# A change to a kernel

A Trainium2 kernel in raw Bass. Each change is traced through the code before it is run; then its result is given, and at the end why.

## The inputs

The reference program's inputs, by name, type and shape:

~~~text
L0_attn_x: float32 [1, 4096, 256]
L0_attn_w_in: float32 [512, 256]
L0_attn_b_in: float32 [512]
L0_attn_A: float32 [256, 64]
L0_attn_Bm: float32 [256, 64]
L0_attn_Cm: float32 [256, 64]
L0_attn_Dv: float32 [256]
L0_attn_w_out: float32 [256, 256]
L0_attn_b_out: float32 [256]
L0_attn_g_norm: float32 [256]
L0_ffn_wg: float32 [256, 8]
L0_ffn_w1: float32 [8, 256, 1024]
L0_ffn_b1: float32 [8, 1024]
L0_ffn_w2: float32 [8, 1024, 256]
L0_ffn_b2: float32 [8, 256]
L1_attn_Wq_down: float32 [256, 1024]
L1_attn_Wk_down: float32 [256, 1024]
L1_attn_Wv_down: float32 [256, 1024]
L1_attn_Wq_up_c: float32 [64, 8]
L1_attn_Wq_up_e: float32 [64, 8]
L1_attn_Wk_up_c: float32 [64, 8]
L1_attn_Wk_up_e: float32 [64, 8]
L1_attn_Wv_up: float32 [64, 16]
L1_attn_Wc: float32 [256, 256]
L1_ffn_input_ids: int32 [2, 128]
L1_ffn_gate_w: float32 [16, 256]
L1_ffn_gate_b: float32 [16]
L1_ffn_w13: float32 [16, 256, 256]
L1_ffn_w2: float32 [16, 256, 128]
L1_ffn_w13_s: float32 [256, 256]
L1_ffn_w2_s: float32 [256, 128]
~~~

## The kernel

This version passes the check below. Parts that the changes do not touch are left out, as marked.

~~~python
from contextlib import ExitStack
import concourse.bass as bass
from concourse import mybir
P = 128
ACT = mybir.ActivationFunctionType
ALU = mybir.AluOpType
AX = mybir.AxisListType
F32 = mybir.dt.float32
BF16 = mybir.dt.bfloat16
U32 = mybir.dt.uint32
F32R = mybir.dt.float32r
T = 4096
D = 256
DH = D // P
TS = 2
TP = T // TS
NS = 64
# ... lines 18 to 29 stand in the diff
CAP = K_MOE * ((T + E_MOE - 1) // E_MOE)
SLOTS = E_MOE * CAP
RMS_EPS = 1e-6
LN_EPS = 1e-5
HIGH, LOW = 0, 1
SPLIT = ((HIGH, HIGH), (LOW, HIGH), (HIGH, LOW))
class Parts:
    pass
class Steps:
    def __init__(self, sem, base=0):
        self.sem, self.base, self.n = sem, base, 0
    def link(self, eng, ins):
        self.n += 1
        ins.then_inc(self.sem, 1)
        eng.wait_ge(self.sem, self.base + self.n)
def project_in(nc, k, a):
    with ExitStack() as ctx:
        sb, sem = k.sbuf(ctx), k.stage_sem
        xT = sb("xsT", [P, DH, TP])
        sq = sb("xsq", [P, 2, DH, CH])
        rms = sb("rms", [P, 2, CH])
        sig = sb("gate_sig", [P, 2, CH])
# ... lines 52 to 69 stand in the diff
                sp.dma_start(xT[:, :, c * CH:(c + 1) * CH],
                             a["xs_T"].rearrange("(h p) t -> p h t", p=P)[:, :, c * CH:(c + 1) * CH]).then_inc(x_in[c], 16)
                if c == 0:
                    sp.dma_start(g[:, :], a["g_norm"].rearrange("(h p) -> p h", p=P),
                                 allow_slow_non_contiguous=True).then_inc(gb_in, 16)
# ... lines 75 to 109 stand in the diff
                dve.wait_ge(x_in[c], 16)
                if c >= 2:
                    dve.wait_ge(meansq, c - 1)
                dve.tensor_tensor(sq[:, c % 2, :, :], xT[:, :, cols], xT[:, :, cols], ALU.mult).then_inc(squares, 1)
            for c in range(NC):
                cols = slice(c * CH, (c + 1) * CH)
                dve.wait_ge(root, c + 1)
                dve.reciprocal(rms[:, c % 2, :], rms[:, c % 2, :]).then_inc(inv_ready, 1)
                dve.wait_ge(inv_ready, c + 1)
# ... lines 119 to 135 stand in the diff
            pe.wait_ge(const_ready, 5)
            for c in range(NC):
                pe.wait_ge(squares, c + 1)
                for h in range(DH):
# ... lines 140 to 165 stand in the diff
            for c in range(NC):
                act.wait_ge(meansq, c + 1)
# ... lines 168 to 334 stand in the diff
        block = loc.enter_context(nc.Block())
        @block.sync
        def _(sp):
            sp.dma_start(k.xpT[:, :, WARM:WARM + TP], a["x_proj"].rearrange("(h p) t -> p h t", p=P)).then_inc(back, 16)
            sp.wait_ge(back, 16)
def scan_steps(nc, k, a):
    U = 8
    with ExitStack() as ctx:
        sb, sem = k.sbuf(ctx), k.stage_sem
        h = sb("seq_h", [P, 2, DH, NS])
        ha = sb("seq_ha", [P, 2, DH, NS])
        u = sb("seq_u", [P, 2, DH, NS])
        junk = sb("seq_junk", [P, NS])
        xs = sb("seq_x", [P, DH, U])
        ys = sb("seq_y", [P, DH, U])
        zeroed, x_slab, ha_ready, u_ready, h_ready, y_ready, y_saved = (sem("seq_" + n) for n in (
            "zeroed", "x_slab", "ha_ready", "u_ready", "h_ready", "y_ready", "y_saved"))
        block = ctx.enter_context(nc.Block())
# ... lines 353 to 385 left out
        def _(act):
            with act.Fori(0, TP // U) as i:
                for t in range(U):
                    act.wait_ge(u_ready, i * U + t + 1)
                    act.activation(h[:, t % 2, :, :], u[:, t % 2, :, :], ACT.Tanh).then_inc(h_ready, 1)
# ... lines 391 to 395 left out
LNG = 4
class Norm:
# ... lines 398 to 402 left out
        added, aggregated, _, _, _ = k.ln_sems
# ... lines 404 to 409 left out
    def root(self, act, g):
        k = self.k
        _, aggregated, root, _, _ = k.ln_sems
        act.wait_ge(aggregated, NT // LNG * self.turn + g + 1)
        act.activation(k.rstd[:, g * LNG:(g + 1) * LNG], k.moments[:, g * LNG:(g + 1) * LNG, 1], ACT.Sqrt,
                       bias=k.eps[:, 1:2]).then_inc(root, 1)
    def apply(self, dve, g):
        k = self.k
        _, _, root, inv, normed = k.ln_sems
# ... lines 419 to 421 left out
        for n in range(g * LNG, (g + 1) * LNG):
            last = dve.tensor_scalar(k.stream[:, n, :], k.stream[:, n, :], k.moments[:, n, 0:1], k.rstd[:, n:n + 1],
                                     ALU.subtract, ALU.mult)
        last.then_inc(normed, 1)
    def wait(self, eng, g):
        eng.wait_ge(self.k.ln_sems[4], NT // LNG * self.turn + g + 1)
NG_LN = NT // LNG
def project_out(nc, k, a, fold):
    norm = Norm(k)
    assert CH == LNG * P
    with ExitStack() as ctx:
        sb, sem = k.sbuf(ctx), k.stage_sem
        w = sb("w_out_sb", [P, DH, D])
        bo = sb("b_out_sb", [P, D])
        wg = sb("wg_sb", [P, DH, E_MOE])
# ... lines 437 to 466 stand in the diff
        def _(dve):
            NC = TP // CH
            for c in range(NC):
                cols = slice(c * CH, (c + 1) * CH)
                for h in range(DH):
                    dve.tensor_tensor(k.gateT[:, h, cols], k.xpT[:, h, WARM + c * CH:WARM + (c + 1) * CH],
                                      k.gateT[:, h, cols], ALU.mult).then_inc(z_ready, 1)
            for i in range(NPAIR):
                if i * 2 % LNG == 0:
                    dve.wait_ge(biased, i * 2 // LNG + 1)
                dve.wait_ge(projected, i + 1)
                pair = k.stream[:, 2 * i:2 * i + 2, :]
                dve.tensor_tensor(pair, pair, ps[:, i % 4, 0:D].unsqueeze(1).to_broadcast([P, 2, D]), ALU.add).then_inc(added, 1)
# ... lines 480 to 550 left out
        block = loc.enter_context(nc.Block())
        @block.gpsimd
        def _(pool):
            pool.iota(iota_i[:, :], pattern=[[1, 16]], base=0, channel_multiplier=0).then_inc(made, 1)
            pool.memset(k.before[:, :], 1.0).then_inc(tri, 1)
            pool.wait_ge(tri, 1)
            pool.affine_select(out=k.before[:, :], in_=k.before[:, :], compare_op=ALU.is_ge, fill=0.0,
                               base=-1, pattern=[[1, P]], channel_multiplier=-1).then_inc(tri, 1)
        @block.vector
        def _(dve):
            dve.wait_ge(made, 1)
            dve.tensor_copy(k.iota[:, :], iota_i[:, :]).then_inc(made, 1)
def route_tokens(nc, k, a, fold):
    with ExitStack() as ctx:
        sb, sem = k.sbuf(ctx), k.stage_sem
# ... lines 566 to 574 left out
        slot = sb("route_slot", [P, K_MOE, NT])
# ... lines 576 to 579 left out
        ps = k.psum
        block = ctx.enter_context(nc.Block())
        @block.sync
        def _(sp):
            fold["store"](sp)
        @block.gpsimd
        def _(pool):
            fold["lows"](pool)
        @block.tensor
        def _(pe):
            fold["tensor"](pe)
            pe.wait_ge(step, 4)
            pe.matmul(ps[:, 6, 0:2 * P], k.before[:, :], pairs[:, :, :, :], start=True, stop=True)
            pe.matmul(ps[:, 5, 0:2 * P], k.ones[:, :], pairs[:, :, :, :], start=True, stop=True).then_inc(prefixed, 1)
        @block.scalar
        def _(act):
            fold["scalar"](act)
            act.wait_ge(gap, 1)
            act.activation(k.gate[:, 1, :], k.gate[:, 0, :], ACT.Exp).then_inc(es, 1)
# ... lines 599 to 653 left out
def experts(nc, k, a):
    ST = CAP // P
    HT = HID // P
    G = CH // P
# ... lines 658 to 661 left out
        sb, sem = k.sbuf(ctx), k.stage_sem
# ... lines 663 to 671 left out
        b1 = sb("b1_sb", [P, E_MOE, HT])
        b2 = sb("b2_sb", [P, E_MOE, D])
        b1e = sb("b1_now", [P, HT])
        b_in, b1_ready, x_in, w1_in, w2_in, w1_high, w1_low, w2_high, w2_low = (sem("moe_" + n) for n in (
            "biases", "b1_ready", "x_in", "w1_in", "w2_in", "w1_high", "w1_low", "w2_high", "w2_low"))
        turned, x_high, x_low, hidden, relued, hid_high, hid_low, summed, saved, y_out, y_free = (sem("moe_" + n) for n in (
            "turned", "x_high", "x_low", "hidden", "relued", "hid_high", "hid_low", "summed", "saved", "y_out", "y_free"))
        ps = k.psum
        block = ctx.enter_context(nc.Block())
# ... lines 681 to 690 left out
            def load_x(e):
                sp.dma_start(xe[:, :, :], a["inbox"][bass.ds(e * CAP, CAP), :].rearrange("(s p) d -> p s d", p=P)).then_inc(x_in, 16)
# ... lines 693 to 830 left out
LAT = 64
NCH = T // CH
QT = CH // P
# ... lines 834 to 838 left out
    sb, sem = k.sbuf(ctx), k.sem
# ... lines 840 to 845 left out
    zeroed, down_in, up_in, folded, copied, turned, high, low = (sem("fold_" + n) for n in (
        "zeroed", "down_in", "up_in", "folded", "copied", "turned", "high", "low"))
    def load(sp):
        for w, src in enumerate((a["wq_down_T"], a["wk_down_T"], a["wv_down_T"])):
# ... lines 850 to 899 left out
def combine_and_project(nc, k, a):
    R = 12
    XR = 3
    NU = NCH * 2
    TURN, QKV = 2, 5
    PLAIN, ROT = 0, 1
    norm = Norm(k)
    with ExitStack() as ctx:
        sb, sem = k.sbuf(ctx), k.stage_sem
        xT = sb("x2_T", [P, 2, DH, XR * CH], F32R)
# ... lines 910 to 914 left out
        parts = sb("qk_split", [P, 2, 2, 2, CH], F32R)
        fetched = [sem(f"fetched{r}") for r in range(R)]
        first, added, turned, x_high, x_low = (sem("combine_" + n) for n in ("first", "added", "turned", "high", "low"))
# ... lines 918 to 920 left out
        projected, high, low = ([sem(f"qkv_{n}{r}") for r in (PLAIN, ROT)] for n in ("projected", "high", "low"))
        v_ones = sem("qkv_v_ones")
        stored = [[sem(f"qkv_stored{r}{b}") for b in (0, 1)] for r in (PLAIN, ROT)]
        ps = k.psum
        def columns(part, i):
            at = i % (2 * XR) * 2 * P
            return xT[:, part, :, at:at + 2 * P].rearrange("c h (p j) -> c h j p", j=2)
        def turn_bank(h):
            return ps[:, 7, h * 2 * P:(h + 1) * 2 * P].rearrange("c (j p) -> c j p", j=2)
        def bank(m, r, rot=0):
# ... lines 931 to 935 left out
        block = ctx.enter_context(nc.Block())
# ... lines 937 to 988 left out
            def project(out, weights, column, w, cols):
                for n, (wp, xp) in enumerate(SPLIT):
                    for h in range(DH):
                        last = pe.matmul(out, weights[:, wp, w, h, column:column + P], xT[:, xp, h, cols],
                                         start=(n == 0 and h == 0), stop=(n == 2 and h == DH - 1))
                return last
# ... lines 995 to 1077 left out
            def add(n, c):
                if c == 0:
                    dve.wait_ge(fetched[n % R], 32 * (n // R + 1))
                else:
                    dve.wait_ge(first, n + 1)
                dve.scalar_tensor_tensor(k.stream[:, n, :], got[:, n % R, c, :], k.gate[:, c, n:n + 1], k.stream[:, n, :],
                                         ALU.mult, ALU.add).then_inc(added if c else first, 1)
# ... lines 1085 to 1129 left out
MIDDLE = ((0, 7), (1, 6), (2, 5), (3, 4))
RISING = ((0, 1), (2, 3), (4, 5), (6, 7))
NPH = NH // 2
NSEG = NPH * len(MIDDLE)
SEGMENTS = RISING + (NPH - 2) * MIDDLE + RISING[::-1]
# ... lines 1135 to 1138 left out
S_BANKS = WIDE_S * RING_S
RING_ST = 7 - S_BANKS
# ... lines 1141 to 1145 left out
    rows = [(n, x, i, m) for n in range(NSEG) for x, qc in enumerate(SEGMENTS[n])
            for i in range(QT * qc, QT * qc + QT) for m in range(qc + 1)]
# ... lines 1148 to 1157 left out
    units, rows = attention_units()
# ... lines 1159 to 1163 left out
    pe, half, act, dve = 0, [0, 0], 0, 0
# ... lines 1165 to 1171 left out
        half[j] = begin + 30 + 0.42 * columns + (110 if diag else 0)
# ... lines 1173 to 1232 left out
        start, _, kind, x = min((c for c in can if c[0] <= soonest + SOON), key=lambda c: c[1])
# ... lines 1234 to 1268 left out
    units, rows = attention_units()
    plan_pe, plan_act, plan_dve, _ = attention_plan()
# ... lines 1271 to 1288 left out
        sb, sem = k.sbuf(ctx), k.stage_sem
# ... lines 1290 to 1303 left out
        consts, cleared, ones_in = (sem("at_" + n) for n in ("consts", "cleared", "ones_in"))
# ... lines 1305 to 1311 left out
        ps = k.psum
        block = ctx.enter_context(nc.Block())
# ... lines 1314 to 1551 left out
        sb, sem = k.sbuf(ctx), k.stage_sem
        wc = sb("wc_sb", [P, DH, D])
        loaded, projected, added = (sem("pa_" + n) for n in ("loaded", "projected", "added"))
        x_turned, high, low = (sem("x3_" + n) for n in ("turned", "high", "low"))
        ps = k.psum
        block = ctx.enter_context(nc.Block())
        @block.sync
        def _(sp):
            sp.dma_start(wc[:, :, :], a["wc"].rearrange("(h p) e -> p h e", p=P)).then_inc(loaded, 16)
# ... lines 1561 to 1585 left out
        def _(act):
            def turn(g):
                for i in range(g * PAIRS_LN, (g + 1) * PAIRS_LN):
                    act.wait_ge(x_turned, i + 1)
                    act.activation(xT[:, HIGH, :, i * 2 * P:(i + 1) * 2 * P],
                                   ps[:, 2 + i % 2, :].rearrange("c (h t) -> c h t", h=DH), ACT.Copy).then_inc(high, 1)
            for n in range(NT):
                if n % LNG == 2 and n // LNG >= 1:
                    norm.root(act, n // LNG - 1)
                if n % LNG == 3 and n // LNG >= 2:
                    turn(n // LNG - 2)
            norm.root(act, NG_LN - 1)
            turn(NG_LN - 2)
            turn(NG_LN - 1)
# ... lines 1600 to 1628 left out
        sb, sem = k.sbuf(ctx), k.stage_sem
# ... lines 1630 to 1642 left out
        loaded, logits, scored, step = (sem("we_" + n) for n in ("loaded", "logits", "scored", "step"))
        ps = k.psum
        block = ctx.enter_context(nc.Block())
        @block.sync
        def _(sp):
            sp.dma_start(wg[:, :, :], a["gate_w_T"].rearrange("(h p) e -> p h e", p=P)).then_inc(loaded, 16)
            sp.dma_start(gb[:, :], a["gate_b"].partition_broadcast(P)).then_inc(loaded, 16)
# ... lines 1650 to 1665 left out
        def _(act):
            act.wait_ge(loaded, 32)
            act.activation(wg_part[:, HIGH, :, :], wg[:, :, :], ACT.Copy).then_inc(w_split, 1)
            for c in range(NCH):
                act.wait_ge(l_chunk, c + 1)
                act.activation(logits_T[:, c * CH:(c + 1) * CH], ps[0:NE, c % 4, :], ACT.Copy).then_inc(l_copied, 1)
            act.wait_ge(logits, 1)
            act.activation(scores[:, :, :], ps[:, 4, :].rearrange("p (n e) -> p n e", e=NE), ACT.Sigmoid).then_inc(scored, 1)
# ... lines 1674 to 1700 left out
def swiglu_experts(nc, k, a, xT, out):
# ... lines 1702 to 1704 left out
    with ExitStack() as ctx:
        sb, sem = k.sbuf(ctx), k.stage_sem
        w_raw = k.attnT[:, 0, 0:WCOLS + D]
        w_part = sb("w_part", [P, 2, 2, WCOLS + D], F32R)
        sig = sb("sig", [P, 2, CH])
# ... lines 1710 to 1712 left out
        w_in, w_high, w_low, stored = (sem("sw_" + n) for n in ("w_in", "w_high", "w_low", "stored"))
        up_done, sig_done, t_done, full, high, low, down_done, added = (sem("sw_" + n) for n in (
            "up", "sig", "t", "full", "high", "low", "down", "added"))
        ps = k.psum
        block = ctx.enter_context(nc.Block())
# ... lines 1718 to 1772 left out
        def _(act):
# ... lines 1774 to 1777 left out
            def sigmoid(e, b, c):
# ... lines 1779 to 1787 left out
            def first():
# ... lines 1789 to 1803 left out
        def _(pool):
            def weights(e, b):
                pool.wait_ge(w_high, e + 1)
                pool.tensor_tensor(w_part[:, b, LOW, :], w_raw[:, :], w_part[:, b, HIGH, :].bitcast(F32), ALU.subtract).then_inc(w_low, 1)
            pool.sem_inc(w_low, 1)
            weights(0, 0)
            with pool.Fori(0, NE // 2) as i:
                weights(2 * i + 1, 1)
                weights(2 * i + 2, 0)
        @block.vector
        def _(dve):
# ... lines 1815 to 1828 left out
            def first():
# ... lines 1830 to 1850 left out
def build_program(nc, a, out):
    with ExitStack() as ctx:
        k = Parts()
        k.passing = []
        def stage_sem(name):
            k.passing.append(nc.alloc_semaphore(name=name))
            return k.passing[-1]
        k.stage_sem = stage_sem
        k.sem = lambda name: nc.alloc_semaphore(name=name)
        k.sbuf = lambda c: (lambda name, shape, dt=F32: c.enter_context(nc.sbuf_tensor(name, shape, dt)))
        sb = k.sbuf(ctx)
        k.psum = ctx.enter_context(nc.psum_tensor("psum", [P, 8, CH], F32))
        k.stream = sb("stream", [P, NT, D])
        k.ident = sb("ident", [P, P])
        k.ones = sb("ones", [P, P])
        k.zeros = sb("zeros", [P, D])
        k.eps = sb("eps", [P, 2])
        k.stats = sb("stats", [P, NT, 6])
        k.moments = sb("moments", [P, NT, 2])
        k.rstd = sb("rstd", [P, NT])
# ... lines 1871 to 1877 stand in the diff
        k.gate = sb("gate", [P, K_MOE, NT])
        k.take = sb("take", [P, K_MOE, NT], U32)
# ... lines 1880 to 1886 left out
def build_attention(nc, k, a, out):
    with ExitStack() as ctx:
        sb = k.sbuf(ctx)
# ... lines 1890 to 1894 left out
        with ExitStack() as inner:
            si = k.sbuf(inner)
# ... lines 1897 to 1901 left out
        xT = sb("x3_T", [P, 2, DH, T], F32R)
        project_attention(nc, k, a, xT)
        free_semaphores(nc, k)
        k.comb = sb("comb", [P, NEX, NT])
        weigh_experts(nc, k, a, xT)
        swiglu_experts(nc, k, a, xT, out)
def build_scan(nc, k, a):
    with ExitStack() as scan:
        ss = k.sbuf(scan)
        k.xpT, k.gateT = ss("xpT", [P, DH, XW]), ss("gateT", [P, DH, TP])
# ... lines 1912 to 1919 stand in the diff
            reload_x(nc, k, a)
# ... lines 1921 to 1924 left out
        with ExitStack() as routing:
            a["fold_parts"] = nc.dram_tensor("fold_parts", [P, 2 * 3 * DH * D], F32).ap()
            a["rot_parts"] = nc.dram_tensor("rot_parts", [P, 2 * 2 * DH * P], F32).ap()
# ... lines 1928 to 1966 left out
    for name, (shape, dt) in SCRATCH.items():
# ... lines 1968 to 1972 left out
~~~

## The check

Each version is built for the chip and then run in the instruction-level simulator with its race detector on. The run must end, and the outputs must be finite and agree with the reference within bounds. A version can fail by a data race, a semaphore race, a deadlock, NaN or inf, wrong values, a read of memory that it has not written, or a refusal by the build. The simulator fills memory that was never written with NaN and refuses most reads of bytes that still belong to an earlier tile.

## Change 1, to the kernel above

~~~diff
--- before.py
+++ after.py
@@ -18,12 +18,16 @@
 NT = T // P
 NPAIR = TP // P
 CH = 512
-CHUNKS = 8
+CHUNKS = 16
 LEN = TP // CHUNKS
 WARM = 20
-BL = 12
-RING_X = 4
-XW = WARM + TP + LEN - BL + 2 * BL
+XW = WARM + TP + LEN
+BX = 4
+BY = 16
+JR, RR = 16, 8
+SEGMENTS = ((0, 8), (8, 32), (32, (WARM + LEN) // BX))
+SEG_ORDER = (0, 2, 1)
+HELD = 32
 E_MOE = 8
 K_MOE = 2
 HID = 1024
@@ -52,18 +56,33 @@
         w = sb("w_in_sb", [P, DH, 2 * D])
         g = sb("g_norm_sb", [P, DH])
         b = sb("b_in_sb", [P, 2 * DH])
-        w_in, gb_in = sem("w_in_in"), sem("gb_in")
+        cm = sb("cm_sb", [P, DH, NS])
+        bexp = sb("b_spread_out", [P, 2, 2, DH, DH, NS], F32R)
+        w_in, gb_in, ab_in = sem("w_in_in"), sem("gb_in"), sem("ab_in")
         x_in = [sem(f"xsT_in{c}") for c in range(TP // CH)]
         const_ready, squares, meansq, root, scaled = (sem(n) for n in (
             "ones_ready", "squares_ready", "meansq_ready", "root_ready", "scaled_ready"))
         inv_ready, projected, drained, sigmoid, gated = (sem(n) for n in (
             "inv_rms_ready", "xz_ready", "xz_drained", "gate_sigmoid", "gate_done"))
-        cm = sb("cm_sb", [P, DH, NS])
-        ab_in, csum, copied, a_copied = (sem(n) for n in ("ab_in", "csum_ready", "csum_copied", "a_copied"))
-        diag = k.stream[:, :, :].rearrange("p n c -> p (n c)").rearrange("p (s q) -> p s q", s=NS)
+        cleared, b_zero, b_high, b_low, b_saved = (sem(n) for n in (
+            "x_rows_cleared", "b_rows_zero", "b_high", "b_low", "b_rows_saved"))
+        summed, copied, y_zero, x_high, x_low = (sem(n) for n in (
+            "csum_ready", "csum_copied", "y_weights_zero", "x_high", "x_low"))
         NC = TP // CH
+        NX = DH * NC
         ps = k.psum
         block = ctx.enter_context(nc.Block())
+        held = k.stream[:, :, :].rearrange("p n c -> p (n c)").rearrange("p (b q h e) -> p b q h e", q=2, h=DH, e=BX * CHUNKS)
+        late = sq[:, :, :, :].rearrange("p i h c -> p (i h c)").rearrange("p (b q h e) -> p b q h e", q=2, h=DH, e=BX * CHUNKS)
+        def x_parts(i):
+            b0, b1 = SEGMENTS[i]
+            return held[:, b0:b1] if b1 <= HELD else late[:, 0:b1 - b0]
+        def x_part(i, part, h):
+            return x_parts(i)[:, :, part, h, :].rearrange("p b (t c) -> p b t c", c=CHUNKS)
+        def x_steps(i, h):
+            b0, b1 = SEGMENTS[i]
+            over = k.xpT[:, h, b0 * BX:b0 * BX + TP].rearrange("p (c l) -> p c l", l=LEN)[:, :, 0:(b1 - b0) * BX]
+            return over.rearrange("p c (b t) -> p b t c", t=BX)
         @block.sync
         def _(sp):
             for c in range(NC):
@@ -75,35 +94,46 @@
                     sp.dma_start(b[:, :], a["b_in"].rearrange("(e p) -> p e", p=P),
                                  allow_slow_non_contiguous=True).then_inc(gb_in, 16)
                     sp.dma_start(w[:, :, :], a["w_in_T"].rearrange("(h p) e -> p h e", p=P)).then_inc(w_in, 16)
-            for dst, src in ((k.A, a["A"]), (k.B, a["Bm"]), (cm, a["Cm"])):
+            for dst, src in ((k.B, a["Bm"]), (k.A, a["A"]), (cm, a["Cm"])):
                 sp.dma_start(dst[:, :, :], src.rearrange("(h p) s -> p h s", p=P)).then_inc(ab_in, 16)
             sp.dma_start(k.Dv[:, :], a["Dv"].rearrange("(h p) -> p h", p=P), allow_slow_non_contiguous=True).then_inc(ab_in, 16)
-            sp.wait_ge(k.zeros_ready, 1)
-            for e in range(8):
-                sp.dma_start(a["inbox"][e * 1024:(e + 1) * 1024, :].rearrange("(s p) c -> p s c", p=P),
-                             k.zeros[:, :].unsqueeze(1).to_broadcast([P, 8, D])).then_inc(k.inbox_zeroed, 16)
-            sp.wait_ge(drained, DH * NC)
+            sp.wait_ge(b_low, DH)
+            sp.dma_start(a["b_rows"], bexp[:, :, :, :, :, :].rearrange("p u q h g s -> p (u q h g s)").bitcast(F32)).then_inc(b_saved, 16)
+            sp.wait_ge(b_saved, 16)
+            for j in range(JR):
+                sp.dma_start(k.Bw[RR * j:RR * j + RR, :, :].bitcast(F32),
+                             a["b_rows"].rearrange("(m j) (r e) -> j r m e", j=JR, r=RR)[j]).then_inc(k.b_in, 16)
+            sp.wait_ge(x_low, DH)
+            for u in range(2):
+                save_x(sp, k, a, 0, u, x_parts(0))
+            sp.wait_ge(cleared, 2)
+            sp.wait_ge(k.rows_saved[0], 32)
+            for blk in range(2):
+                load_x_rows(sp, k, a, blk)
+            for n, i in enumerate(SEG_ORDER[1:]):
+                sp.wait_ge(x_low, DH * (n + 2))
+                for u in range(2):
+                    save_x(sp, k, a, i, u, x_parts(i))
             sp.dma_start(a["x_proj"].rearrange("(h p) t -> p h t", p=P), k.xpT[:, :, WARM:WARM + TP]).then_inc(k.x_saved, 16)
             sp.wait_ge(ab_in, 64)
+            sp.wait_ge(k.rows_saved[len(SEGMENTS) - 1], 32)
         @block.gpsimd
         def _(pool):
             pool.memset(k.ident[:, :], 0.0).then_inc(const_ready, 1)
             pool.memset(k.ones[:, :], 1.0).then_inc(const_ready, 1)
             pool.memset(k.eps[:, 0:1], RMS_EPS).then_inc(const_ready, 1)
             pool.memset(k.eps[:, 1:2], LN_EPS).then_inc(const_ready, 1)
-            pool.memset(k.zeros[:, :], 0.0).then_inc(k.zeros_ready, 1)
             pool.wait_ge(const_ready, 4)
             pool.affine_select(out=k.ident[:, :], in_=k.ident[:, :], compare_op=ALU.not_equal, fill=1.0,
                                base=0, pattern=[[-1, P]], channel_multiplier=1).then_inc(const_ready, 1)
-            pool.wait_ge(const_ready, 5)
-            pool.wait_ge(copied, 1)
-            for s in range(0, NS, 16):
-                pool.tensor_tensor(diag[:, s:s + 16, :], k.ident[:, :].unsqueeze(1).to_broadcast([P, 16, P]),
-                                   k.csum[:, 0, s:s + 16].unsqueeze(2).to_broadcast([P, 16, P]), ALU.mult).then_inc(k.diags, 1)
+            pool.memset(bexp[:, :, :, :, :, :].bitcast(F32), 0.0).then_inc(b_zero, 1)
+            for i in range(2):
+                pool.memset(k.X[:, i, :, :, :].bitcast(F32), 0.0).then_inc(cleared, 1)
+            pool.memset(k.Wy[:, :, :], 0.0).then_inc(y_zero, 1)
+            pool.memset(k.zeros[:, :], 0.0).then_inc(k.zeros_ready, 1)
         @block.vector
         def _(dve):
-            dve.memset(k.xpT[:, :, 0:WARM], 0.0)
-            dve.memset(k.xpT[:, :, WARM + TP:], 0.0)
+            dve.memset(k.xpT[:, :, 0:WARM], 0.0).then_inc(drained, 1)
             dve.wait_ge(gb_in, 32)
             for c in range(NC):
                 cols = slice(c * CH, (c + 1) * CH)
@@ -119,17 +149,31 @@
                 for h in range(DH):
                     dve.scalar_tensor_tensor(xT[:, h, cols], xT[:, h, cols], g[:, h:h + 1], rms[:, c % 2, :],
                                              ALU.mult, ALU.mult).then_inc(scaled, 1)
-                if c == NC - 1:
-                    dve.wait_ge(csum, 1)
-                    dve.tensor_copy(k.csum[:, 0, :], ps[:, 1, 0:NS]).then_inc(copied, 1)
-                    dve.tensor_copy(k.csum[:, 1, :], ps[:, 1, 0:NS]).then_inc(copied, 1)
-                    dve.tensor_copy(ps[:, 0, 0:DH * NS].rearrange("p (h s) -> p h s", h=DH), k.A[:, :, :]).then_inc(a_copied, 1)
+                if c == 0:
+                    dve.wait_ge(b_high, DH)
+                    for h in range(DH):
+                        dve.tensor_tensor(bexp[:, LOW, :, h, h, :], k.B[:, h, :].unsqueeze(1).to_broadcast([P, 2, NS]),
+                                          bexp[:, HIGH, :, h, h, :].bitcast(F32), ALU.subtract).then_inc(b_low, 1)
+            dve.wait_ge(meansq, NC)
+            for n, i in enumerate(SEG_ORDER):
+                for h in range(DH):
+                    dve.wait_ge(x_high, DH * n + h + 1)
+                    dve.tensor_tensor(x_part(i, LOW, h).bitcast(F32R), x_steps(i, h), x_part(i, HIGH, h), ALU.subtract).then_inc(x_low, 1)
+            dve.wait_ge(summed, 1)
+            dve.tensor_copy(k.A2[:, :], ps[:, 0, 0:P]).then_inc(copied, 1)
+            dve.tensor_copy(k.csum[:, 0, :], ps[:, 2, 0:NS]).then_inc(copied, 1)
+            dve.tensor_copy(k.csum[:, 1, :], ps[:, 2, 0:NS]).then_inc(copied, 1)
+            dve.wait_ge(y_zero, 1)
+            for h in range(DH):
+                rows = slice(h * NS, (h + 1) * NS)
+                spots = k.Wy[rows, :, :].rearrange("p t m -> p (t m)")[:, h:h + (BY - 1) * (2 * BY + DH) + 1:2 * BY + DH]
+                dve.tensor_copy(spots, ps[rows, 1, 0:1].to_broadcast([NS, BY])).then_inc(copied, 1)
             for c in range(NC):
                 cols = slice(c * CH, (c + 1) * CH)
                 for h in range(DH):
                     n = c * DH + h
                     dve.wait_ge(sigmoid, n + 1)
-                    dve.scalar_tensor_tensor(k.gateT[:, h, cols], ps[:, 4 + n % 2, :], b[:, DH + h:DH + h + 1],
+                    dve.scalar_tensor_tensor(k.gateT[:, h, cols], ps[:, 4 + n % 4, :], b[:, DH + h:DH + h + 1],
                                              sig[:, n % 2, :], ALU.add, ALU.mult).then_inc(gated, 1)
         @block.tensor
         def _(pe):
@@ -140,26 +184,35 @@
                     last = pe.matmul(ps[:, c, :], k.ones[:, :], sq[:, c % 2, h, :], start=(h == 0), stop=(h == DH - 1))
                 last.then_inc(meansq, 1)
             pe.wait_ge(w_in, 16)
+            def project(e, c, bank):
+                for h in range(DH):
+                    last = pe.matmul(ps[:, bank, :], w[:, h, e * P:(e + 1) * P], xT[:, h, c * CH:(c + 1) * CH],
+                                     start=(h == 0), stop=(h == DH - 1))
+                last.then_inc(projected, 1)
             for c in range(NC):
-                if c == 1:
-                    pe.wait_ge(ab_in, 64)
-                    pe.wait_ge(root, NC)
-                    for h in range(DH):
-                        last = pe.matmul(ps[:, 1, 0:NS], k.ones[:, :], cm[:, h, :], start=(h == 0), stop=(h == DH - 1))
-                    last.then_inc(csum, 1)
-                cols = slice(c * CH, (c + 1) * CH)
                 pe.wait_ge(scaled, DH * (c + 1))
-                for e in range(2 * DH):
-                    bank = 6 + e if e < DH else 4 + (e - DH)
-                    if c >= 1:
-                        if e < DH:
-                            pe.wait_ge(drained, DH * (c - 1) + e + 1)
-                        else:
-                            pe.wait_ge(gated, DH * (c - 1) + e - DH + 1)
-                    for h in range(DH):
-                        last = pe.matmul(ps[:, bank, :], w[:, h, e * P:(e + 1) * P], xT[:, h, cols],
-                                         start=(h == 0), stop=(h == DH - 1))
-                    last.then_inc(projected, 1)
+                for e in range(DH):
+                    n = c * DH + e
+                    if n >= 4:
+                        pe.wait_ge(drained, 1 + n - 3)
+                    project(e, c, 4 + n % 4)
+            pe.wait_ge(ab_in, 64)
+            pe.wait_ge(root, NC)
+            pe.transpose(ps[:, 0, 0:P], k.A[:, :, :].rearrange("p h s -> p (h s)"), k.ident[:, :])
+            for h in range(DH):
+                pe.matmul(ps[:, 2, 0:NS], k.ones[:, :], cm[:, h, :], start=(h == 0), stop=(h == DH - 1))
+            for rows in (slice(0, NS), slice(NS, P)):
+                for h in range(DH):
+                    last = pe.matmul(ps[rows, 1, 0:1], cm[:, h, :], k.ones[:, 0:1], start=(h == 0), stop=(h == DH - 1))
+            last.then_inc(summed, 1)
+            for c in range(NC):
+                for e in range(DH):
+                    n = c * DH + e
+                    if n < 4:
+                        pe.wait_ge(drained, 1 + NX - 4 + n + 1)
+                    else:
+                        pe.wait_ge(gated, n - 3)
+                    project(DH + e, c, 4 + n % 4)
         @block.scalar
         def _(act):
             act.wait_ge(const_ready, 5)
@@ -168,167 +221,186 @@
                 if c >= 2:
                     act.wait_ge(scaled, DH * (c - 1))
                 act.activation(rms[:, c % 2, :], ps[:, c, :], ACT.Sqrt, bias=k.eps[:, 0:1], scale=1.0 / D).then_inc(root, 1)
-            for c in range(NC):
-                cols = slice(c * CH, (c + 1) * CH)
-                for e in range(2 * DH):
-                    act.wait_ge(projected, 2 * DH * c + e + 1)
-                    if e < DH:
-                        act.activation(k.xpT[:, e, WARM + c * CH:WARM + (c + 1) * CH], ps[:, 6 + e, :], ACT.Identity, bias=b[:, e:e + 1]).then_inc(drained, 1)
-                    else:
-                        n = c * DH + e - DH
-                        if n >= 2:
-                            act.wait_ge(gated, n - 1)
-                        act.activation(sig[:, n % 2, :], ps[:, 4 + n % 2, :], ACT.Sigmoid, bias=b[:, e:e + 1]).then_inc(sigmoid, 1)
+            act.wait_ge(ab_in, 16)
+            act.wait_ge(b_zero, 1)
+            for h in range(DH):
+                act.activation(bexp[:, HIGH, :, h, h, :], k.B[:, h, :].unsqueeze(1).to_broadcast([P, 2, NS]), ACT.Copy).then_inc(b_high, 1)
+            for n in range(NX):
+                c, e = n // DH, n % DH
+                act.wait_ge(projected, n + 1)
+                act.activation(k.xpT[:, e, WARM + c * CH:WARM + (c + 1) * CH], ps[:, 4 + n % 4, :], ACT.Identity, bias=b[:, e:e + 1]).then_inc(drained, 1)
+            act.wait_ge(drained, 1 + NX)
+            act.wait_ge(meansq, NC)
+            for i in SEG_ORDER:
+                for h in range(DH):
+                    act.activation(x_part(i, HIGH, h).bitcast(F32R), x_steps(i, h), ACT.Copy).then_inc(x_high, 1)
+            for n in range(NX):
+                e = n % DH
+                act.wait_ge(projected, NX + n + 1)
+                if n >= 2:
+                    act.wait_ge(gated, n - 1)
+                act.activation(sig[:, n % 2, :], ps[:, 4 + n % 4, :], ACT.Sigmoid, bias=b[:, DH + e:DH + e + 1]).then_inc(sigmoid, 1)
+def save_x(eng, k, a, i, u, parts):
+    b0, b1 = SEGMENTS[i]
+    rows = 2 * DH * BX * CHUNKS
+    eng.dma_start(a["x_rows"][b0:b1, :, u * rows:(u + 1) * rows].rearrange("b p e -> p b e"),
+                  parts.rearrange("p b q h e -> p b (q h e)")).then_inc(k.rows_saved[i], 16)
+def load_x_rows(sp, k, a, blk):
+    for j in range(JR):
+        sp.dma_start(k.X[RR * j:RR * j + RR, blk % 2, :, j, :].bitcast(F32),
+                     a["x_rows"][blk].rearrange("(m j) (r e) -> j r m e", j=JR, r=RR)[j]).then_inc(k.rows_in[blk % 2], 16)
 def scan_chunks(nc, k, a):
-    GW = CHUNKS * NS
-    NB = (WARM + LEN) // BL
-    B0 = WARM // BL
-    T0 = WARM % BL
-    NLOOP = 5
-    CUT = 48
-    GROUPS = ((slice(0, 1), slice(0, CUT)), (slice(1, 2), slice(0, CUT)), (slice(0, 2), slice(CUT, NS)))
-    NG = len(GROUPS)
+    STEPS = WARM + LEN
+    NBX = STEPS // BX
+    NBY = LEN // BY
+    G = 4
+    GD = P // G
+    GW = GD * CHUNKS
+    POOL_D = 88
+    RING = 3
     with ExitStack() as ctx:
         sb, sem = k.sbuf(ctx), k.stage_sem
-        hist = sb("h_hist", [P, 2, BL, DH, GW])
-        diag = k.stream[:, :, :].rearrange("p n c -> p (n c)").rearrange("p (s q) -> p s q", s=NS)
-        xb = sb("x_times_b", [P, RING_X, DH, GW])
-        xs = sb("x_slab", [P, 2, DH, CHUNKS, BL])
-        warm = sb("warm_end", [P, DH, GW])
-        diff = sb("seam_diff", [P, DH, NS, CHUNKS - 1])
+        hist = sb("h_ring", [P, RING, P, CHUNKS])
+        ha = sb("h_times_a", [P, P, CHUNKS])
+        warm = sb("warm_end", [P, P, CHUNKS])
+        yT = sb("y_turned", [P, CHUNKS, 2 * BY])
         count = sb("seam_count", [P, 1])
-        xs_ready, xb_ready, ha_ready, u_ready, h_ready, y_done, y_taken, h_zero, warm_kept = (
-            sem("ch_" + n) for n in ("xs", "xb", "ha", "u", "h", "y_done", "y_taken", "h_zero", "warm"))
+        xb_ready, pool_ha, dve_ha, u_ready, h_ready, y_step, y_turned, y_taken, warm_kept = (
+            sem("ch_" + n) for n in ("xb", "pool_ha", "dve_ha", "u", "h", "y_step", "y_turned", "y_taken", "warm"))
         compared, counted, summed, told = (sem("ch_" + n) for n in ("compared", "counted", "summed", "told"))
+        k.x_in = [sem(f"po_x_in{g}") for g in range(NG_LN)]
         ps = k.psum
-        ha, A = ps[:, 3:5, :], ps[:, 0, 0:DH * NS].rearrange("p (h s) -> p h s", h=DH)
+        pool_parts = [(32 * g, min(32 * g + 32, POOL_D)) for g in range(G) if 32 * g < POOL_D]
+        NPP = len(pool_parts)
         block = ctx.enter_context(nc.Block())
-        def part(tile, i):
-            halves, states = GROUPS[i]
-            return tile.rearrange("p h (s c) -> p h s c", s=NS)[:, halves, states, :]
-        def over_chunks(tile, i):
-            halves, states = GROUPS[i]
-            shape = [P, halves.stop - halves.start, states.stop - states.start, CHUNKS]
-            return tile[:, halves, states].unsqueeze(3).to_broadcast(shape)
-        def u(i):
-            if i < DH:
-                return ps[:, 5 + i, 0:CUT * CHUNKS].rearrange("p (h s c) -> p h s c", h=1, c=CHUNKS)
-            return ps[:, 7, 0:DH * (NS - CUT) * CHUNKS].rearrange("p (h s c) -> p h s c", h=DH, c=CHUNKS)
+        def u(g):
+            return ps[:, 4 + g, :].rearrange("p (d c) -> p d c", c=CHUNKS)
+        def state(t, d0, d1):
+            return hist[:, t % RING, d0:d1, :]
+        @block.sync
+        def _(sp):
+            loaded = 0
+            for blk in range(2, NBX):
+                for i, (b0, b1) in enumerate(SEGMENTS):
+                    if b0 == blk and i:
+                        sp.wait_ge(k.rows_saved[i], 32)
+                sp.wait_ge(xb_ready, G * BX * (blk - 1))
+                load_x_rows(sp, k, a, blk)
+                if blk >= 12 and loaded < NG_LN:
+                    for i in range(1, len(SEGMENTS)):
+                        if loaded == 0:
+                            sp.wait_ge(k.rows_saved[i], 32)
+                    rows = slice(loaded * LNG // 2, (loaded + 1) * LNG // 2)
+                    sp.dma_start(k.stream[:, :, :].rearrange("p (i j) c -> p i (j c)", j=2)[:, rows, :],
+                                 a["x"].rearrange("(i p j) c -> p i (j c)", p=P, j=2)[:, rows, :]).then_inc(k.x_in[loaded], 16)
+                    if loaded == 0:
+                        sp.wait_ge(k.zeros_ready, 1)
+                    sp.dma_start(a["inbox"][loaded * 1024:(loaded + 1) * 1024, :].rearrange("(s p) c -> p s c", p=P),
+                                 k.zeros[:, :].unsqueeze(1).to_broadcast([P, 8, D])).then_inc(k.inbox_zeroed, 16)
+                    loaded += 1
+        @block.tensor
+        def _(pe):
+            def products(t):
+                blk, tl = t // BX, t % BX
+                if tl == 0:
+                    pe.wait_ge(k.rows_in[blk % 2], 16 * JR * (blk // 2 + 1))
+                for g in range(G):
+                    if t:
+                        pe.wait_ge(h_ready, G * (t - 1) + g + 1)
+                    for m in (2 * g, 2 * g + 1):
+                        half = (m % 2) * JR * CHUNKS
+                        last = pe.matmul(ps[:, 4 + g, half:half + JR * CHUNKS], k.Bw[:, m, :],
+                                         k.X[:, blk % 2, m, :, tl * CHUNKS:(tl + 1) * CHUNKS], start=True, stop=True)
+                    last.then_inc(xb_ready, 1)
+            def outputs(t):
+                n = t - WARM
+                by, tl = n // BY, n % BY
+                if tl == 0 and by >= 2:
+                    pe.wait_ge(y_turned, by - 1)
+                pe.wait_ge(h_ready, G * (t + 1))
+                for g in range(G):
+                    last = pe.matmul(ps[GD * g:GD * (g + 1), 1 + by % 2, :], k.Wy[:, tl, :],
+                                     state(t, GD * g, GD * (g + 1)).rearrange("p d c -> p (d c)"), start=(tl == 0), stop=(tl == BY - 1))
+                last.then_inc(y_step, 1)
+            pe.wait_ge(k.b_in, 16 * JR)
+            for t in range(STEPS + 1):
+                if t < STEPS:
+                    products(t)
+                if t - 1 >= WARM:
+                    outputs(t - 1)
+            pe.wait_ge(counted, 1)
+            pe.matmul(ps[:, 4, 0:1], k.ones[:, :], count[:, :], start=True, stop=True).then_inc(summed, 1)
+        @block.gpsimd
+        def _(pool):
+            for t in range(1, STEPS):
+                for g, (d0, d1) in enumerate(pool_parts):
+                    pool.wait_ge(h_ready, G * (t - 1) + g + 1)
+                    pool.tensor_tensor(ha[:, d0:d1, :], state(t - 1, d0, d1),
+                                       k.A2[:, d0:d1].unsqueeze(2).to_broadcast([P, d1 - d0, CHUNKS]), ALU.mult).then_inc(pool_ha, 1)
         @block.vector
         def _(dve):
-            dve.memset(hist[:, 1, BL - 1, :, :], 0.0).then_inc(h_zero, 1)
-            def columns(B):
-                return k.xpT[:, :, bass.ds(B * BL, TP)].rearrange("p h (c l) -> p h c l", l=LEN)[:, :, :, 0:BL]
-            def steps(B, slot):
-                for t in range(BL):
-                    prev = hist[:, slot, t - 1] if t else hist[:, 1 - slot, BL - 1]
-                    for i in range(NG):
-                        n = NG * BL * B + NG * t + i
-                        if isinstance(n, int) and n < NG:
-                            dve.wait_ge(h_zero, 1)
-                        else:
-                            dve.wait_ge(h_ready, n - NG + 1)
-                        dve.tensor_tensor(part(ha, i), part(prev, i), over_chunks(A, i), ALU.mult).then_inc(ha_ready, 1)
-                    for i in range(NG):
-                        n = NG * BL * B + NG * t + i
-                        dve.wait_ge(xb_ready, n + 1)
-                        dve.wait_ge(ha_ready, n + 1)
-                        dve.tensor_tensor(u(i), part(ha, i), part(xb[:, t % RING_X], i), ALU.add).then_inc(u_ready, 1)
-            def take_y(B, bank, first=0):
-                dve.wait_ge(y_done, B - B0 + 1)
-                cols = columns(B)
-                for h in range(DH):
-                    y = ps[:, 1 + bank, 0:BL * DH * CHUNKS].rearrange("p (t h c) -> p h c t", t=BL, h=DH)[:, h, :, first:]
-                    last = dve.scalar_tensor_tensor(cols[:, h, :, first:], cols[:, h, :, first:], k.Dv[:, h:h + 1], y, ALU.mult, ALU.add)
-                last.then_inc(y_taken, 1)
-            for B in range(NLOOP):
-                steps(B, B % 2)
-                if B > B0:
-                    if B == B0 + 1:
+            def decay(t):
+                dve.wait_ge(h_ready, G * t)
+                dve.tensor_tensor(ha[:, POOL_D:P, :], state(t - 1, POOL_D, P),
+                                  ps[:, 0, POOL_D:P].unsqueeze(2).to_broadcast([P, P - POOL_D, CHUNKS]), ALU.mult).then_inc(dve_ha, 1)
+            def add(t, g):
+                dve.wait_ge(xb_ready, G * t + g + 1)
+                if g < NPP:
+                    dve.wait_ge(pool_ha, NPP * (t - 1) + g + 1)
+                if GD * (g + 1) > POOL_D:
+                    dve.wait_ge(dve_ha, t)
+                dve.tensor_tensor(u(g), u(g), ha[:, GD * g:GD * (g + 1), :], ALU.add).then_inc(u_ready, 1)
+            def turn_y(by):
+                dve.wait_ge(y_step, BY * (by + 1))
+                if by:
+                    dve.wait_ge(y_taken, by)
+                dve.transpose(yT[:, :, :], ps[:, 1 + by % 2, :].rearrange("p (d c) -> p c d", c=CHUNKS)).then_inc(y_turned, 1)
+            def take_y(by, h):
+                dve.wait_ge(y_turned, by + 1)
+                cols = k.xpT[:, h, WARM:WARM + TP].rearrange("p (c l) -> p c l", l=LEN)[:, :, by * BY:(by + 1) * BY]
+                y = yT[:, :, :].rearrange("p c (t h) -> p c t h", h=DH)[:, :, :, h]
+                last = dve.scalar_tensor_tensor(cols, cols, k.Dv[:, h:h + 1], y, ALU.mult, ALU.add)
+                if h == DH - 1:
+                    last.then_inc(y_taken, 1)
+            for t in range(1, STEPS):
+                by, tl = (t - WARM) // BY - 1, (t - WARM) % BY
+                add(t, 0)
+                add(t, 1)
+                decay(t)
+                add(t, 2)
+                add(t, 3)
+                if by >= 0 and tl == 2:
+                    turn_y(by)
+                elif by >= 0 and tl in (4, 6):
+                    if by == 0:
                         dve.wait_ge(k.x_saved, 16)
-                    take_y(B - 1, (B - 1) % 2, T0 if B == B0 + 1 else 0)
-            with dve.Fori(0, (NB - NLOOP) // 2) as i:
-                for j in range(2):
-                    steps(2 * i + NLOOP + j, (NLOOP + j) % 2)
-                    take_y(2 * i + NLOOP + j - 1, (NLOOP + j - 1) % 2)
-            dve.wait_ge(h_ready, NG * (WARM + LEN))
-            dve.wait_ge(warm_kept, NG)
-            for g in range(DH):
-                last = dve.tensor_tensor(diff[:, g, :, :], warm[:, g, :].rearrange("p (s c) -> p s c", s=NS)[:, :, 1:],
-                                         hist[:, (NB - 1) % 2, BL - 1, g, :].rearrange("p (s c) -> p s c", s=NS)[:, :, 0:CHUNKS - 1], ALU.not_equal)
-            last.then_inc(compared, 1)
+                    take_y(by, (tl - 4) // 2)
+            dve.wait_ge(h_ready, G * STEPS)
+            dve.wait_ge(warm_kept, G)
+            diff = ha[:, :, :].rearrange("p d c -> p (d c)")[:, 0:P * (CHUNKS - 1)]
+            dve.tensor_tensor(diff.rearrange("p (d c) -> p d c", c=CHUNKS - 1), warm[:, :, 1:], state(STEPS - 1, 0, P)[:, :, 0:CHUNKS - 1],
+                              ALU.not_equal).then_inc(compared, 1)
+            turn_y(NBY - 1)
             dve.wait_ge(compared, 1)
-            dve.tensor_reduce(count[:, :], diff[:, :, :, :].rearrange("p h s c -> p (h s c)"), AX.X, ALU.add).then_inc(counted, 1)
-            take_y(NB - 1, (NB - 1) % 2)
+            dve.tensor_reduce(count[:, :], diff, AX.X, ALU.add).then_inc(counted, 1)
+            for h in range(DH):
+                take_y(NBY - 1, h)
             dve.wait_ge(summed, 1)
-            dve.tensor_copy(k.bad[:, :], ps[:, 7, 0:1]).then_inc(told, 1)
+            dve.tensor_copy(k.bad[:, :], ps[:, 4, 0:1]).then_inc(told, 1)
             dve.wait_ge(told, 1)
-        @block.gpsimd
-        def _(pool):
-            def products(B, slot):
-                pool.wait_ge(xs_ready, B + 1)
-                for t in range(BL):
-                    for i in range(NG):
-                        n = NG * BL * B + NG * t + i
-                        if not isinstance(n, int) or n >= NG * RING_X:
-                            pool.wait_ge(u_ready, n - NG * RING_X + 1)
-                        halves, states = GROUPS[i]
-                        out = part(xb[:, t % RING_X], i).rearrange("p h s c -> p h c s")
-                        shape = list(out.shape)
-                        x = xs[:, slot, halves, :, t].unsqueeze(3).to_broadcast(shape)
-                        b = k.B[:, halves, states].unsqueeze(2).to_broadcast(shape)
-                        pool.tensor_tensor(out, x, b, ALU.mult).then_inc(xb_ready, 1)
-            for B in range(3):
-                products(B, B % 2)
-            with pool.Fori(0, (NB - 3) // 2) as i:
-                for j in range(2):
-                    products(2 * i + 3 + j, (3 + j) % 2)
         @block.scalar
         def _(act):
-            def slab(B, slot):
-                src = k.xpT[:, :, bass.ds(B * BL, TP)].rearrange("p h (c l) -> p h c l", l=LEN)[:, :, :, 0:BL]
-                if not isinstance(B, int) or B >= 2:
-                    act.wait_ge(xb_ready, NG * BL * (B - 1))
-                act.activation(xs[:, slot, :, :, :], src, ACT.Copy).then_inc(xs_ready, 1)
-            def steps(B, slot):
-                for t in range(BL):
-                    if t == BL // 2 and not (isinstance(B, int) and B == NB - 1):
-                        slab(B + 1, 1 - slot)
-                    for i in range(NG):
-                        n = NG * BL * B + NG * t + i
-                        act.wait_ge(u_ready, n + 1)
-                        if isinstance(B, int) and B * BL + t == WARM - 1:
-                            act.activation(part(warm, i), u(i), ACT.Tanh).then_inc(warm_kept, 1)
-                        act.activation(part(hist[:, slot, t], i), u(i), ACT.Tanh).then_inc(h_ready, 1)
-            slab(0, 0)
-            for B in range(NLOOP):
-                if B >= B0 + 2:
-                    act.wait_ge(y_done, B - B0 - 1)
-                steps(B, B % 2)
-            with act.Fori(0, (NB - NLOOP) // 2) as i:
-                for j in range(2):
-                    act.wait_ge(y_done, 2 * i + NLOOP + j - B0 - 1)
-                    steps(2 * i + NLOOP + j, (NLOOP + j) % 2)
-        @block.tensor
-        def _(pe):
-            pe.wait_ge(k.diags, 4)
-            def outputs(B, j):
-                pe.wait_ge(h_ready, NG * BL * (B + 1))
-                for s in range(NS):
-                    last = pe.matmul(ps[:, 1 + j, 0:BL * DH * CHUNKS], diag[:, s, :],
-                                     hist[:, j, :, :, :].rearrange("p t h (s c) -> p (t h) s c", s=NS)[:, :, s, :],
-                                     start=(s == 0), stop=(s == NS - 1))
-                last.then_inc(y_done, 1)
-            for B in range(B0, NLOOP):
-                if B >= B0 + 2:
-                    pe.wait_ge(y_taken, B - B0 - 1)
-                outputs(B, B % 2)
-            with pe.Fori(0, (NB - NLOOP) // 2) as i:
-                for j in range(2):
-                    pe.wait_ge(y_taken, 2 * i + NLOOP + j - B0 - 1)
-                    outputs(2 * i + NLOOP + j, (NLOOP + j) % 2)
-            pe.wait_ge(counted, 1)
-            pe.matmul(ps[:, 7, 0:1], k.ones[:, :], count[:, :], start=True, stop=True).then_inc(summed, 1)
+            for t in range(STEPS):
+                if t - RING >= WARM:
+                    act.wait_ge(y_step, t - RING - WARM + 1)
+                for g in range(G):
+                    if t:
+                        act.wait_ge(u_ready, G * (t - 1) + g + 1)
+                    else:
+                        act.wait_ge(xb_ready, g + 1)
+                    if t == WARM - 1:
+                        act.activation(warm[:, GD * g:GD * (g + 1), :], u(g), ACT.Tanh).then_inc(warm_kept, 1)
+                    act.activation(state(t, GD * g, GD * (g + 1)), u(g), ACT.Tanh).then_inc(h_ready, 1)
 def reload_x(nc, k, a):
     with ExitStack() as loc:
         back = k.sem("x_back")
@@ -437,30 +509,21 @@
         xt = sb("route_xT", [P, 2, DH, CH])
         logits_T = sb("route_logits_T", [E_MOE, T])
         loaded, bo_in, biased, wg_in, z_ready, projected, added = (sem("po_" + n) for n in ("loaded", "bo_in", "biased", "wg_in", "z", "proj", "added"))
-        x_in = [sem(f"po_x_in{g}") for g in range(NG_LN)]
         turned, copied, l_done, l_copied, scored = (sem("route_" + n) for n in ("turned", "copied", "l_done", "l_copied", "scored"))
         ps = k.psum
         block = ctx.enter_context(nc.Block())
         @block.sync
         def _(sp):
-            def load_x(g):
-                rows = slice(g * LNG // 2, (g + 1) * LNG // 2)
-                sp.dma_start(k.stream[:, :, :].rearrange("p (i j) c -> p i (j c)", j=2)[:, rows, :],
-                             a["x"].rearrange("(i p j) c -> p i (j c)", p=P, j=2)[:, rows, :]).then_inc(x_in[g], 16)
             sp.dma_start(w[:, :, :], a["w_out_T"].rearrange("(h p) e -> p h e", p=P)).then_inc(loaded, 16)
             sp.dma_start(bo[:, :], a["b_out"].partition_broadcast(P)).then_inc(bo_in, 16)
-            load_x(0)
-            load_x(1)
             sp.dma_start(wg[:, :, :], a["wg"].rearrange("(h p) e -> p h e", p=P)).then_inc(wg_in, 16)
-            for g in range(2, NG_LN):
-                load_x(g)
             fold["load"](sp)
         @block.gpsimd
         def _(pool):
             fold["zeros"](pool)
             pool.wait_ge(bo_in, 16)
             for g in range(NG_LN):
-                pool.wait_ge(x_in[g], 16)
+                pool.wait_ge(k.x_in[g], 16)
                 tiles = k.stream[:, g * LNG:(g + 1) * LNG, :]
                 pool.tensor_tensor(tiles, tiles, bo[:, :].unsqueeze(1).to_broadcast([P, LNG, D]), ALU.add).then_inc(biased, 1)
         @block.vector
@@ -1871,7 +1934,6 @@
         k.ln_sems = [k.sem("ln_" + n) for n in ("stats", "aggregated", "root", "inv", "normed")]
         k.ln_turn = 0
         k.x_saved = k.sem("x_saved")
-        k.diags = k.sem("diags")
         k.zeros_ready, k.inbox_zeroed = k.sem("zeros_ready"), k.sem("inbox_zeroed")
         k.iota = sb("iota", [P, 16])
         k.before = sb("before", [P, P])
@@ -1912,8 +1974,19 @@
         k.Dv = ss("Dv_sb", [P, DH])
         k.bad = ss("bad", [P, 1], mybir.dt.int32)
         k.A, k.B, k.csum = (ss(n, [P, DH, NS]) for n in ("A_sb", "B_sb", "csum_sb"))
-        project_in(nc, k, a)
-        scan_chunks(nc, k, a)
+        k.rows_saved = [k.stage_sem(f"x_rows_saved{i}") for i in range(len(SEGMENTS))]
+        k.rows_in = [k.stage_sem(f"x_rows_in{i}") for i in range(2)]
+        k.b_in = k.stage_sem("b_rows_in")
+        a["x_rows"] = nc.dram_tensor("x_rows", [(WARM + LEN) // BX, P, RR * BX * CHUNKS], F32).ap()
+        a["b_rows"] = nc.dram_tensor("b_rows", [P, RR * P], F32).ap()
+        with ExitStack() as inner:
+            si = k.sbuf(inner)
+            k.X = si("x_spread", [P, 2, P // JR, JR, BX * CHUNKS], F32R)
+            k.Bw = si("b_spread", [P, P // JR, P], F32R)
+            k.A2 = si("a_turned", [P, P])
+            k.Wy = si("y_weights", [P, BY, 2 * BY])
+            project_in(nc, k, a)
+            scan_chunks(nc, k, a)
         seams = nc.values_load(k.bad[0:1, 0:1], min_val=0, max_val=P * D * NS)
         with nc.If(seams > 0):
             nc.all_engine_barrier()
~~~

### Trace

1. The diff, hunk by hunk.
 - Constants: CHUNKS 16, so LEN = 2048/16 = 128; XW = 20+2048+128 = 2196; SEGMENTS (0,8), (8,32), (32,37); BX 4, BY 16, JR 16, RR 8.
 - project_in tiles: `cm` moved; new `bexp`; new semaphores; `held` over k.stream; `late` over `sq`.
 - project_in sync: B loads first; `b_rows` and `x_rows` go through DRAM; the inbox zeroing leaves.
 - project_in gpsimd: diag products leave; memsets of bexp, k.X, k.Wy arrive, and that of k.zeros moves to the end.
 - project_in vector: b_low at c == 0, x_low parts, the copies of A2, csum and Wy, gate banks 4..7.
 - project_in tensor: x projections first, then transpose and sums, then gates.
 - project_in scalar: root loop kept, then b_high, drains, x_high, sigmoids.
 - scan_chunks is rewritten: X and Bw matmuls into banks 4..7, y in banks 1 and 2, ring of 3.
 - project_out: x loads move to the scan as k.x_in. build: k.diags goes, new inner tiles and DRAM tensors arrive.

2. Shapes of the views. k.stream holds 32·256 = 8192 elements; `held` uses 2·2·64 = 256 per block, so 32 blocks. `late`: sq has 2·2·512 = 2048 elements, 8 blocks, of which 5 are used. x_steps for i = 2 slices columns 128 to 2176, within 2196, and its last read column is 128+15·128+19 = 2067, the last column of WARM+TP. The tail memset that was removed is therefore not missed.

3. DRAM rows. save_x writes 256 elements per u, two of them, against x_rows' 512. load_x_rows views 128 partitions as (m=8, j=16) and 512 as (r=8, e=64), destination `k.X[8j:8j+8, blk%2, :, j, :]` = [8, 8, 64]. Bw: 1024 = 8·128, with r = (u q h) and e = (g s). Both agree. The SBUF partitions come from dim 0.

4. Space. In KiB per partition, approximately: stream 32, gateT 16, xpT 17.2, X 64, Bw 4, A2 0.5, Wy 2, xsT 16, sq 8, rms 4, sig 4, w 4, bexp 4, and small tiles of a few KiB: about 180, below the roughly 208 usable. The scan drops the project_in tiles for 24+8+8+2. No refusal shows.

5. Operand legality. Does the tensor engine write legal outputs? `ps[rows, 1, 0:1]` starts at partition 0 or 64, and `ps[GD*g:GD*(g+1), ...]` at 0, 32, 64, 96 with 32 columns of Wy: legal column tiles. `add` reads one PSUM and one SBUF tensor, and `decay` has hist in SBUF with A in bank 0, so at most one PSUM input each. GpSimd `ha` products read hist and k.A2, both SBUF. The transpose handles 32 columns per chunk in 32×32 blocks. Nothing refused here.

6. project_in vector and scalar, traced together. NC = 2048/512 = 4, DH = 2. The vector's scaling loop, per c: `dve.wait_ge(root, c + 1)`, reciprocal, two multiplies each `.then_inc(scaled, 1)`, and now, inside the same loop, `if c == 0: dve.wait_ge(b_high, DH)`. Scalar: `for c in range(NC)` waits `meansq`, then `if c >= 2: act.wait_ge(scaled, DH * (c - 1))`, then Sqrt into rms with root. Only after that loop, at outer indentation, come `act.wait_ge(ab_in, 16)`, `act.wait_ge(b_zero, 1)` and the activations that raise `b_high`.
 Question: can the scalar queue leave its root loop before the vector gets past c = 0?
 - Scalar c = 0, 1: no scaled wait; root = 2.
 - Vector c = 0: scaled = 2, then it stops at b_high >= 2 with b_high = 0.
 - Scalar c = 2: needs scaled >= 2·1 = 2, met; root = 3.
 - Scalar c = 3: needs scaled >= 2·2 = 4. The third and fourth increments come from the vector's c = 1 trip, behind its b_high wait.
 b_high has one producer, the scalar loop after c = 3. So the vector waits for b_high with scaled = 2, and the scalar waits for scaled = 4 with b_high = 0.

7. Could anything open that ring? `scaled` is raised only in the vector's scaling multiply; `b_high` only in the two scalar Copies. Each wait holds its own engine's in-order instruction stream; the Trainium skill states that ScalarE and VectorE queues are strict FIFO, so neither the Copies nor the c = 1 multiplies can overtake. The root loop's meansq condition does not matter: meansq for c = 2 and 3 needs squares, which the vector's earlier loop produces (`if c >= 2: dve.wait_ge(meansq, c - 1)`), before the scaling loop. The ring is reached on every schedule. c = 3 exists because NC is 4; with NC = 3 the c = 2 threshold would be met.

8. Who else stops? Tensor does `pe.wait_ge(scaled, DH * (c + 1))`: c = 0 passes at 2, c = 1 waits for 4. Sync waits `b_low` >= 2, which never comes. GpSimd finishes its memsets. The block cannot end, so scan_chunks is never entered.

9. Anything earlier that fails? Before the ring: loads of xT, squares, means in banks 0..3, roots, and first projections into banks 4 and 5. `xT` is waited per chunk through x_in; `g` and `b` through gb_in 32; the bexp memset has b_zero, awaited before the first write by scalar. rms slot c % 2: Sqrt c = 2 overwrites slot 0 after scaled >= 2, so both readers of slot 0 are done. No race, NaN or unwritten read is met first.

10. Remaining places, briefly. Hist slot t % 3 is reused under y_step, and each group's Tanh at t waits for u_ready of step t−1, whose add follows pool_ha or dve_ha; bank 4+g is refilled after h_ready of the previous step. The rows_in threshold 16·16·(blk//2+1) is a full total for that parity, with the next load of the parity held by xb_ready. Inbox loads run at blk 12 to 19, eight of them. None of these precedes the ring.

11. Weighing. One fault is certain and early: the scalar root at c = 3 and the vector's b_high wait at c = 0 hold each other. It depends on no timing. The build shows no refusal for shapes, space or operands in the printed lines, though unseen builder checks leave a little doubt. The forecast is that project_in never completes.

Verdict before the run: it deadlocks (chance of passing: 3 in 100).

### Result

The version deadlocked.

~~~text
DeadlockException: Deadlock detected!
simulate(): machine quiescent with 33 timeline(s) still parked — deadlock:
  core 0 I-163: parked on SemWait { wait: SyncWait { sync_type: semaphore, id: 165, ant_name: Some("b_high"), wait_mode: sem_ge_imm, wait_value: Some(2), wait_reg: None }, receive_overhead_ns: 7 }
  core 0 I-238: parked on SemWait { wait: SyncWait { sync_type: semaphore, id: 157, ant_name: Some("scaled_ready"), wait_mode: sem_ge_imm, wait_value: Some(4), wait_reg: None }, receive_overhead_ns: 29 }
[cut]
~~~

## Trying a fix

Step 6 found this ring: I-163 is the vector's `b_high` wait for 2; I-238's `scaled_ready` 4 fits scalar at `c = 3` and tensor at `c = 1`. Waiting after the last scaling multiply suffices. The `ab_in` wait for 16, miscountable across four DMAs, becomes 64.

~~~diff
--- before.py
+++ after.py
@@ -150,5 +150,5 @@
                     dve.scalar_tensor_tensor(xT[:, h, cols], xT[:, h, cols], g[:, h:h + 1], rms[:, c % 2, :],
                                              ALU.mult, ALU.mult).then_inc(scaled, 1)
-                if c == 0:
+                if c == NC - 1:
                     dve.wait_ge(b_high, DH)
                     for h in range(DH):
@@ -222,5 +222,5 @@
                     act.wait_ge(scaled, DH * (c - 1))
                 act.activation(rms[:, c % 2, :], ps[:, c, :], ACT.Sqrt, bias=k.eps[:, 0:1], scale=1.0 / D).then_inc(root, 1)
-            act.wait_ge(ab_in, 16)
+            act.wait_ge(ab_in, 64)
             act.wait_ge(b_zero, 1)
             for h in range(DH):
~~~

All eight `scaled` increments now precede the `b_high` wait, so the root loop ends and the Copies run. The four `ab_in` loads need no engine, so 64 always arrives; at 16, increments of A, `cm` or `Dv` could stand in for those of B. No space or count changes. The rewritten scan has never run, and whether left-out lines keep `k.x_in` intact until `project_out` is unseen; its printed waits recount cleanly. Chance of passing: 77 in 100.

The patched version produced NaN or inf.

~~~text
NonfiniteError: x_rows has 4096 nan elements, 100%
~~~

### A second try, on top of the first

The first fault is gone: `b_low` and `x_low` came, and rows now load. The hidden fault is a name. The attention code, lower in the file, assigns `SEGMENTS = RISING + (NPH - 2) * MIDDLE + RISING[::-1]`, so every function sees that tuple at build, where entry 0 is `(0, 1)`. `save_x` for segment 0 therefore writes only `x_rows[0:1]`, and `load_x_rows(sp, k, a, 1)` reads block 1, never written. One of its DMAs reads 8 x 8 x 64 = 4096 elements, the message's number, all NaN. The change added the earlier `SEGMENTS`. The scan needs its three ranges under a name of their own; renaming there covers all its uses, while left-out attention lines may use the old name.

~~~diff
--- before.py
+++ after.py
@@ -26,5 +26,5 @@
 BY = 16
 JR, RR = 16, 8
-SEGMENTS = ((0, 8), (8, 32), (32, (WARM + LEN) // BX))
+X_SEGMENTS = ((0, 8), (8, 32), (32, (WARM + LEN) // BX))
 SEG_ORDER = (0, 2, 1)
 HELD = 32
@@ -76,10 +76,10 @@
         late = sq[:, :, :, :].rearrange("p i h c -> p (i h c)").rearrange("p (b q h e) -> p b q h e", q=2, h=DH, e=BX * CHUNKS)
         def x_parts(i):
-            b0, b1 = SEGMENTS[i]
+            b0, b1 = X_SEGMENTS[i]
             return held[:, b0:b1] if b1 <= HELD else late[:, 0:b1 - b0]
         def x_part(i, part, h):
             return x_parts(i)[:, :, part, h, :].rearrange("p b (t c) -> p b t c", c=CHUNKS)
         def x_steps(i, h):
-            b0, b1 = SEGMENTS[i]
+            b0, b1 = X_SEGMENTS[i]
             over = k.xpT[:, h, b0 * BX:b0 * BX + TP].rearrange("p (c l) -> p c l", l=LEN)[:, :, 0:(b1 - b0) * BX]
             return over.rearrange("p c (b t) -> p b t c", t=BX)
@@ -117,5 +117,5 @@
             sp.dma_start(a["x_proj"].rearrange("(h p) t -> p h t", p=P), k.xpT[:, :, WARM:WARM + TP]).then_inc(k.x_saved, 16)
             sp.wait_ge(ab_in, 64)
-            sp.wait_ge(k.rows_saved[len(SEGMENTS) - 1], 32)
+            sp.wait_ge(k.rows_saved[len(X_SEGMENTS) - 1], 32)
         @block.gpsimd
         def _(pool):
@@ -242,5 +242,5 @@
                 act.activation(sig[:, n % 2, :], ps[:, 4 + n % 4, :], ACT.Sigmoid, bias=b[:, DH + e:DH + e + 1]).then_inc(sigmoid, 1)
 def save_x(eng, k, a, i, u, parts):
-    b0, b1 = SEGMENTS[i]
+    b0, b1 = X_SEGMENTS[i]
     rows = 2 * DH * BX * CHUNKS
     eng.dma_start(a["x_rows"][b0:b1, :, u * rows:(u + 1) * rows].rearrange("b p e -> p b e"),
@@ -282,5 +282,5 @@
             loaded = 0
             for blk in range(2, NBX):
-                for i, (b0, b1) in enumerate(SEGMENTS):
+                for i, (b0, b1) in enumerate(X_SEGMENTS):
                     if b0 == blk and i:
                         sp.wait_ge(k.rows_saved[i], 32)
@@ -288,5 +288,5 @@
                 load_x_rows(sp, k, a, blk)
                 if blk >= 12 and loaded < NG_LN:
-                    for i in range(1, len(SEGMENTS)):
+                    for i in range(1, len(X_SEGMENTS)):
                         if loaded == 0:
                             sp.wait_ge(k.rows_saved[i], 32)
@@ -1975,5 +1975,5 @@
         k.bad = ss("bad", [P, 1], mybir.dt.int32)
         k.A, k.B, k.csum = (ss(n, [P, DH, NS]) for n in ("A_sb", "B_sb", "csum_sb"))
-        k.rows_saved = [k.stage_sem(f"x_rows_saved{i}") for i in range(len(SEGMENTS))]
+        k.rows_saved = [k.stage_sem(f"x_rows_saved{i}") for i in range(len(X_SEGMENTS))]
         k.rows_in = [k.stage_sem(f"x_rows_in{i}") for i in range(2)]
         k.b_in = k.stage_sem("b_rows_in")
~~~

Segments 0, 1 and 2 now save blocks 0 to 7, 8 to 31 and 32 to 36, so all 37 blocks are written and each load follows its `rows_saved` wait. The last wait falls on index 2, which `SEG_ORDER` does save. Fewer semaphores are made. The scan has still not run past its loads, and left-out lines decide whether `k.x_in` lasts until `project_out`; both keep the chance from being high. Chance of passing: 77 in 100.

The patched version passed the check.

The run confirms both patches together on the simulator; the version was not run on a chip. They cure the ring and the name clash. No run tested `ab_in` at 64 alone. The `LOW` parts of `bexp` give up their place at `c == 0`, and the Copies now await A, `cm` and `Dv` too. By the printed code, Copies ahead of scalar's `c = 3` wait, with a semaphore for B, would also do.

"its printed waits recount cleanly" is false: under the later `SEGMENTS` the scan's sync code waits for `rows_saved` entries above index 2, and nothing raises those. The last such wait in `project_in`, on `rows_saved[len(SEGMENTS) - 1]`, has the same fault. The scan had not begun when the first try failed, because block 1 loads in `project_in`.

## Why change 1 failed

A wait inside a loop also holds back that loop's later increments. The rule comes from the code plus the Trainium skill's strict FIFO for ScalarE and VectorE. A chip would hang too. Before the change, the loop's `csum` wait stood at `c == NC - 1`, after every `scaled` increment.

Second rule: a function reads a module-level name when it runs, so the last binding counts. Before the change, the attention code's binding was the only one in the printed lines.

The trace in hindsight. The forecast was right, and steps 6 and 7 decided it by the real cause. Two steps are false.

Step 2: "8 blocks, of which 5 are used" and "slices columns 128 to 2176". The later `SEGMENTS` binding gives index 2 the pair (4, 5): `late` is unused, the slice is 16 to 2064, and the last column read is 16 + 15·128 + 3 = 1939.

Step 10: "waits for u_ready of step t−1". Adds begin at t = 1, so `G * (t - 1) + g + 1` is the add of step t. Its inbox writes at blocks 12 to 19 hold only for the intended ranges; under the later binding sync would stop before them, at `rows_saved` entries that nothing raises.

The trace named no second fault. It missed the rebinding, which the first try's run showed, and the shared `ab_in` count, which no run tested alone. The first result settled that the build accepts the kernel, step 11's open doubt; the scan first ran to its end in the patched version, which passed the check.

To carry over. When a change adds a wait inside one engine's loop, find where the producer stands in its own in-order stream, and run that engine's loop to its last trip. For a new module-level name, search for a later binding.
